# A change to a kernel

A Trainium2 kernel in raw Bass. Each change is traced through the code before it is run; then its result is given, and at the end why.

## The inputs

The reference program's inputs, by name, type and shape:

~~~text
L0_attn_u: float32 [2, 4096, 256]
L0_attn_pre_norm_w: float32 [256]
L0_attn_in_proj_w: float32 [768, 256]
L0_attn_short_w: float32 [768, 1, 3]
L0_attn_short_b: float32 [768]
L0_attn_log_poles: float32 [256, 16, 1]
L0_attn_residues: float32 [256, 16]
L0_attn_D_skip: float32 [256]
L0_attn_out_proj_w: float32 [256, 256]
L0_attn_post_norm_w: float32 [256]
L0_attn_l1_w: float32 [672, 256]
L0_attn_l2_w: float32 [672, 256]
L0_attn_l3_w: float32 [256, 672]
L0_ffn_W1: float32 [1024, 256]
L0_ffn_b1: float32 [1024]
L0_ffn_W2: float32 [256, 1024]
L0_ffn_b2: float32 [256]
L0_ffn_scale: float32 []
~~~

## The kernel

This version passes the check below. Parts that the changes do not touch are left out, as marked.

~~~python
from contextlib import ExitStack
import concourse.bass as bass
from concourse import mybir
ALU = mybir.AluOpType
ACT = mybir.ActivationFunctionType
F32 = mybir.dt.float32
F32R = mybir.dt.float32r
P = 128
B, L, D = 2, 4096, 256
TOKENS = B * L
KB = D // P
STATES = 16
TAPS = 3
ZB = 3 * D // P
CH = P
COLS = TOKENS // CH
BC = L // CH
FF = 672
FULL, REST = FF // P, FF % P
FB = FULL + 1
H = 1024
HB = H // P
EPS_LN, EPS_RMS = 1e-5, 1e-6
TA = 512
CA = TA // P
# ... lines 26 to 30 left out
QUAD = 4
TOEPS_EARLY = 6
TC = 256
CC = TC // P
UC = TOKENS // TC
UCB = UC // B
LORA = 4
def valid(n, units):
    return 0 <= n < units
def wait(eng, sem, value):
    if value > 0:
        eng.wait_ge(sem, value)
# ... lines 43 to 50 left out
def build(nc, x, pre_w, in_w, short_w, short_b, lp_chan, lp_group, lp_flat, res_chan, res_group,
          d_skip, out_w, post_w, l1_w, l2_w, l3_w, w1, b1, w2, b2, scale, out):
    x2_dram = nc.dram_tensor("x2_scratch", (P, KB, TOKENS), F32, kind="Internal").ap()
    taps_dram = nc.dram_tensor("taps_scratch", (D, 2 * CH), F32, kind="Internal").ap()
    toep_dram = nc.dram_tensor("toep_scratch", (GROUPS - TOEPS_EARLY, P, GC, CH), F32, kind="Internal").ap()
    lora_dram = nc.dram_tensor("lora_scratch", (4 * LORA, D), F32, kind="Internal").ap()
# ... lines 57 to 68 left out
        x2s = sb(whole, "x2s", [P, KB, TC])
        x2_in = sem(whole, "x2_in")
        y_first = [sem(whole, f"y_first{i}") for i in range(3)]
        yin = sb(whole, "yin", [P, KB, TC])
        mark = sb(whole, "mark", [P, 1])
        seq = sb(whole, "seq", [P, P, KB, COLS])
# ... lines 75 to 99 left out
def phase_a(nc, whole, sb, ps, sem, v):
    ident, neg_half, seq = v["ident"], v["neg_half"], v["seq"]
    norm_scale, norm_shift = v["norm_scale"], v["norm_shift"]
    x2_dram, taps_dram = v["x2_dram"], v["taps_dram"]
# ... lines 104 to 106 left out
    OVER, SLOTS, XBUFS = TAPS - 1, 4, 3
    ORDER = (2, 4, 3, 5, 0, 1)
    NORMED = {2: (0,), 4: (1,), 5: (2, 3)}
    with ExitStack() as ctx:
# ... lines 111 to 119 left out
        back = sb(ctx, "back", [P, CH])
# ... lines 121 to 124 left out
        xa = sb(ctx, "xa", [P, XBUFS, CA, D])
# ... lines 126 to 133 left out
        zt = [sb(ctx, f"zt_{s}", [P, 2, KB, TA], F32R) for s in "hl"]
# ... lines 135 to 138 left out
        ps_t = [ps(ctx, f"ps_t{b}", [P, TA]) for b in range(KB)]
# ... lines 140 to 148 left out
        S = {n: sem(ctx, "a_" + n) for n in names.split()}
        CHAIN = 9
        x_rows = v["x"].rearrange("(n c p) d -> n p c d", c=CA, p=P)
# ... lines 152 to 160 left out
        def steps():
            return range(-2, UA + 2)
# ... lines 163 to 338 left out
            def turned_high(u, b):
                act.wait_ge(S["zt_done"], KB * u + b + 1)
                wait(act, S["z_mm"], ZB * (u - 1))
                nc.scalar.activation(zt[0][:, u % 2, b], ps_t[b][:], ACT.Copy).then_inc(S["zh_done"], 1)
# ... lines 343 to 394 left out
            def measure(u, c):
                if c == 0:
                    dve.wait_ge(x_in[u % XBUFS], 16 * (u // XBUFS + 1))
                    wait(dve, S["chain"], CHAIN * (u - 2) + 2)
                nc.vector.bn_stats(stats[:, u % 2, c], xa[:, u % XBUFS, c]).then_inc(S["bn_done"], 1)
# ... lines 400 to 413 left out
            def turned_low(u, b):
                dve.wait_ge(S["zh_done"], KB * u + b + 1)
                high = zt[0][:, u % 2, b]
                nc.vector.tensor_tensor(zt[1][:, u % 2, b], ps_t[b][:], high.bitcast(F32), ALU.subtract
                                        ).then_inc(S["zl_done"], 1)
# ... lines 419 to 497 left out
            def keep_running(dst, count):
                for _ in range(count):
                    nc.tensor.transpose(dst, ident[:], ident[:])
# ... lines 501 to 535 left out
def phase_b(nc, sb, ps, sem, v):
    seq, taps_dram = v["seq"], v["taps_dram"]
    lpg, rg, lpb_first, poles_in, bconst = (v[n] for n in "lpg rg lpb_first poles_in bconst".split())
    to_end, ahead, own, later = (v[n] for n in "to_end ahead own later".split())
    TOEPS, HALF = 8, P // 2
# ... lines 541 to 544 left out
    with ExitStack() as ctx:
# ... lines 546 to 745 left out
        def _(pe):
# ... lines 747 to 779 left out
            def from_states(n):
                pe.wait_ge(spread_done, (n + 1) * SIDES)
                pe.wait_ge(scan_done, (n + 1) * SIDES)
                for g in range(n * SIDES, (n + 1) * SIDES):
                    at = g % DEPTH
                    for a in range(2):
                        for r in range(2):
                            rows = slice(r * HALF, (r + 1) * HALF)
# ... lines 788 to 803 left out
def phase_c(nc, sb, ps, sem, v):
    ident, neg_half, seq = v["ident"], v["neg_half"], v["seq"]
# ... lines 806 to 808 left out
    x2_dram, lora_dram, yin = v["x2_dram"], v["lora_dram"], v["yin"]
    FFN_AT, OUT_AT, KEPT = 2, 3, 3
    LAST, HIGHS_FIRST = UC - 1, 6
    PASSES = ((0, 0), (0, 1), (1, 0))
    PASSES_T = ((0, 0), (1, 0), (0, 1))
# ... lines 814 to 823 stand in the diff
                              (("we1_h", [P, KB, H]), ("we2_h", [P, HB, D])))
        with ExitStack() as weights_made:
            base1 = sb(weights_made, "base1", [P, KB, H])
            base2 = sb(weights_made, "base2", [P, HB, D])
# ... lines 828 to 832 left out
        xa = sb(ctx, "xa_c", [P, CC, D])
        xb = sb(ctx, "xb_c", [P, CC, D])
        x2s = v["x2s"]
        yt = [sb(ctx, f"yt_{s}", [P, KB, TC], F32R) for s in "hl"]
        yrow = sb(ctx, "yrow", [P, 2, CC, D])
        rows = sb(ctx, "rows", [P, CC, D])
        zt = [sb(ctx, f"mt_{s}", [P, KB, TC], F32R) for s in "hl"]
        xt = [sb(ctx, f"xt_{s}", [P, KB, TC], F32R) for s in "hl"]
# ... lines 841 to 844 left out
        x1 = sb(ctx, "x1", [P, KEPT, CC, D])
# ... lines 846 to 848 left out
        frow = sb(ctx, "frow", [P, CC, D])
        odd = sb(ctx, "odd", [P, KB, 2 * LORA])
        bn = sb(ctx, "bn", [P, 3, CC, 6])
        mva = sb(ctx, "mva", [P, CC, 2])
        mvx = sb(ctx, "mvx", [P, CC, 2])
        mvf = sb(ctx, "mvf", [P, CC, 2])
        sc = sb(ctx, "sc", [P, 4, CC])
        mean_a = sb(ctx, "mean_a", [P, KEPT, CC])
        shift = sb(ctx, "shift", [P, 3, CC])
        sums = sb(ctx, "sums", [P, CC])
        mark_act = sb(ctx, "mark_act", [P, 1])
        ps_t = ps(ctx, "ps_rt", [P, KB, TC])
        ps_o = ps(ctx, "ps_o", [P, CC, D])
# ... lines 862 to 868 stand in the diff
                   x_scale xn_done xt_mm xh_done xl_done h_mm hid_done hh_even hh_odd hl_done w2_mm f_done
                   f_stat f_var f_scale f_shift f_norm f_bare x_bare out_done lora_out even_in odd_done weight_add
                   weight_high weight_low1 weight_low2"""
        S = {n: sem(ctx, "c_" + n) for n in names.split()}
        S["x2_in"] = v["x2_in"]
        base1_in = [sem(ctx, f"c_base1_in{q}") for q in range(LORA)]
        x_rows = v["x"].rearrange("(n c p) d -> n p c d", c=CC, p=P)
        out_rows = v["out"].rearrange("(n c p) d -> n p c d", c=CC, p=P)
        PIECES = LORA + KB
# ... lines 878 to 888 left out
        def steps():
            return range(-1, UC + OUT_AT)
        def batch_of_rows(n):
            return (n - 1) // UCB if valid(n - 1, UC) and (n - 1) % UCB == 0 else None
        def batch_of_weights(n):
# ... lines 894 to 899 stand in the diff
            def load_base1(made):
                for q in range(LORA):
                    span = slice(q * D, (q + 1) * D)
                    wait(sp, S["h_mm"], HB * (UCB * made - 1) + (q + 1) * D // P)
                    sp.dma_start(base1[:, :, span], v["w1"].rearrange("(k p) h -> p k h", p=P)[:, :, span]
                                 ).then_inc(base1_in[q], 16)
            def load_base2(made):
                wait(sp, S["w2_mm"], UCB * made)
                sp.dma_start(base2[:], v["w2"].rearrange("(m p) o -> p m o", p=P)).then_inc(S["base2_in"], 16)
# ... lines 909 to 921 stand in the diff
                if first is not None:
                    sp.wait_ge(S["weight_add"], ADDS * first + ADDS // 2)
                    load_even(LORA)
                if made is not None:
                    sp.wait_ge(S["xn_done"], CC * n)
                    sp.dma_start(lora_dram, rows[1:1 + 4 * LORA, 0, :]).then_inc(S["lora_out"], 16)
# ... lines 928 to 938 stand in the diff
                        sp.dma_start(out_rows[w][:, c], xa[:, c]).then_inc(S["rows_out"], 16)
                elif valid(w, UC):
                    sp.wait_ge(S["out_done"], w + 1)
# ... lines 942 to 950 stand in the diff
                    load_base2(0)
                    sp.dma_start(b1s[:], v["b1"]).then_inc(S["consts_in"], 16)
                    sp.dma_start(b2s[:], bass.AP(v["b2"].tensor, 0, [[0, P], [1, D]])).then_inc(S["consts_in"], 16)
                    sp.dma_start(scale_s[:], bass.AP(v["scale"].tensor, 0, [[0, P], [1, 1]])
                                 ).then_inc(S["consts_in"], 16)
                elif valid(n + 1, UC):
                    sp.wait_ge(S["x1_done"], CC * (n + 1))
                    sp.dma_start(xb[:], x_rows[n + 1]).then_inc(S["xb_in"], 16)
                if made:
                    load_base2(made)
            sp.wait_ge(S["rows_out"], 16 * (LAST + CC))
# ... lines 962 to 997 left out
        def _(act):
            def high_parts(made, pieces):
                for i in pieces:
                    adds = KB * (i + 1) if i < LORA else LORA * (KB + i - LORA + 1)
                    act.wait_ge(S["weight_add"], ADDS * made + adds)
                    src, high, low = piece(i)
                    nc.scalar.activation(high, src, ACT.Copy).then_inc(S["weight_high"], 1)
            def load_table(function):
                nc.scalar.activation(mark_act[:], neg_half[:, 0, 0:1], function)
            def first_norm(n):
                act.wait_ge(S["xa_in"], 16 * (n + 1))
                for c in range(CC):
                    col = n * CC + c
                    nc.scalar.activation(xa[:, c], xa[:, c], ACT.Identity, scale=ln_scale[:, col:col + 1],
                                         bias=ln_shift[:, col:col + 1]).then_inc(S["xhat_done"], 1)
            def product_high(n, m):
                act.wait_ge(S["prod_done"], FB * n + m + 1)
                if m == 0:
                    wait(act, S["m_mm"], n)
                high, src = product_views(m)[:2]
                nc.scalar.activation(high, src, ACT.Copy).then_inc(S["ph_done"], 1)
            def mlp_gate(n, m):
                act.wait_ge(S["ml_mm"], FB * n + m + 1)
                wait(act, S["prod_done"], FB * n + m - 1)
                rows_of = slice(0, P) if m < FULL else slice(REST, 2 * REST)
                nc.scalar.activation(gate[rows_of, m % 2], ring[m % RING][rows_of, 0],
                                     ACT.Gelu_apprx_tanh).then_inc(S["gate_done"], 1)
            def last_norm(w, c):
                act.wait_ge(S["f_shift"], 3 * (w + 1))
                act.wait_ge(S["f_stat"], 2 * CC * (w + 1))
                nc.scalar.activation(frow[:, c], frow[:, c], ACT.Identity, scale=sc[:, 2, c:c + 1],
                                     bias=shift[:, 2, c:c + 1]).then_inc(S["f_norm"], 1)
            def hidden(h):
# ... lines 1031 to 1033 left out
                for m in range(HB):
                    b = HB * h + m
                    act.wait_ge(S["h_mm"], b + 1)
# ... lines 1037 to 1040 left out
                    wait(act, S["hl_done"], b - HIDS + 1)
                    nc.scalar.activation(hid[:, m % HIDS], block_of, ACT.Gelu,
                                         bias=b1s[:, m:m + 1]).then_inc(S["hid_done"], 1)
# ... lines 1044 to 1095 stand in the diff
                if first is not None:
                    high_parts(first, range(LORA, PIECES))
        @block.vector
        def _(dve):
            def measure(src, kind, stat):
                for c in range(CC):
                    nc.vector.bn_stats(bn[:, kind, c], src[:, c]).then_inc(S[stat], 1)
            def aggregate(kind, mv, stat, var, n):
                aggregate_after(dve, nc.vector, mark[:], S[stat], 2 * CC * n + CC)
                for c in range(CC):
                    nc.vector.bn_aggr(mv[:, c], bn[:, kind, c]).then_inc(S[stat], 1)
                dve.wait_ge(S[stat], 2 * CC * (n + 1))
                nc.vector.tensor_scalar(sc[:, kind], mv[:, :, 1], EPS_LN, None, ALU.add
                                        ).then_inc(S[var], 1)
# ... lines 1110 to 1133 stand in the diff
                wait(dve, S["pl_done"], b - 1)
                if m < FULL:
                    value, gated = ring[m % RING][:, 1], gate[:, m % 2]
                else:
                    value, gated = ring[m % RING][0:REST, 0], gate[REST:2 * REST, m % 2]
# ... lines 1139 to 1144 left out
            def product_low(n, m):
# ... lines 1146 to 1148 left out
                else:
                    dve.wait_ge(S["prod_done"], FB * n + m + 1)
                    nc.vector.tensor_copy(high, src).then_inc(S["high_here"], 1)
                    dve.wait_ge(S["high_here"], (FB - ACT_HIGHS) * n + m - ACT_HIGHS + 1)
                if m == FULL:
                    nc.vector.tensor_copy(pstack[REST:2 * REST], src).then_inc(S["stacked"], 1)
# ... lines 1155 to 1161 stand in the diff
                                            sc[:, 1, c:c + 1], ALU.subtract, ALU.mult
                                            ).then_inc(S["xn_done"], 1)
            def hidden_low(h, m):
                b = HB * h + m
                if m % 2:
                    dve.wait_ge(S["hid_done"], b + 1)
                    if m == 1:
                        wait(dve, S["w2_mm"], h)
                    nc.vector.tensor_copy(ht[0][:, m], hid[:, m % HIDS]).then_inc(S["hh_odd"], 1)
                    dve.wait_ge(S["hh_odd"], HB // 2 * h + m // 2 + 1)
                else:
                    dve.wait_ge(S["hh_even"], HB // 2 * h + m // 2 + 1)
                    dve.wait_ge(S["hid_done"], b + 1)
                split_low(ht[1][:, m], hid[:, m % HIDS], ht[0][:, m], "hl_done")
            def scaled_odd(made):
                dve.wait_ge(S["xl_done"], UCB * made + 1)
                dve.wait_ge(S["consts_in"], 16 * 3)
                cols = [t[:, :, 2:2 + 4 * LORA:2].bitcast(F32) for t in xt]
                nc.vector.tensor_tensor(odd[:], cols[0], cols[1], ALU.add).then_inc(S["odd_done"], 1)
                dve.wait_ge(S["odd_done"], 2 * made + 1)
                nc.vector.tensor_scalar(odd[:], odd[:], scale_s[:, 0:1], None, ALU.mult
                                        ).then_inc(S["odd_done"], 1)
# ... lines 1184 to 1186 left out
            def up_weights(made, q):
                dve.wait_ge(S["odd_done"], 2 * made + 2)
                dve.wait_ge(S["even_in"], 32 * made + 16)
                dve.wait_ge(base1_in[q], 16 * (made + 1))
                for kb in range(KB):
                    add_rank_one(base1[:, kb, q * D:(q + 1) * D], even[:, q], odd[:, kb, q:q + 1])
            def down_weights(made, i):
                dve.wait_ge(S["even_in"], 32 * made + 32)
                dve.wait_ge(S["base2_in"], 16 * (made + 1))
                span = D // LORA
                for q in range(LORA):
                    add_rank_one(piece(i)[0][:, :, q * span:(q + 1) * span],
                                 even[:, q].rearrange("p (a r) -> p r a", r=LORA),
                                 odd[:, i - LORA, LORA + q:LORA + q + 1])
            def low_part(made, i, done):
                dve.wait_ge(S["weight_high"], PIECES * made + i + 1)
                src, high, low = piece(i)
                split_low(low, src, high, done)
# ... lines 1205 to 1216 left out
            def last_chunks(w):
# ... lines 1218 to 1222 left out
                for c, bank in enumerate((ps_w, ps_m)):
# ... lines 1224 to 1238 left out
                    nc.vector.scalar_tensor_tensor(xa[:, c], xa[:, c], sc[:, 2, c:c + 1], kept[:, c],
                                                   ALU.mult, ALU.add).then_inc(S["out_done"], 1)
            def output(w):
# ... lines 1242 to 1250 stand in the diff
                    last_sum(w)
                if valid(n, UC):
# ... lines 1253 to 1259 stand in the diff
                if valid(n, UC):
# ... lines 1261 to 1283 stand in the diff
                if valid(h, UC):
                    for m in range(HB):
                        hidden_low(h, m)
                        if m == 3 and valid(w, UC) and not late(w) and valid(n, UC):
# ... lines 1288 to 1349 stand in the diff
                            pe.wait_ge(*there)
                    mm = nc.tensor.matmul(out, lhs(a, kk), rhs(b, kk), start=(j == 0),
                                          stop=(closed and j == len(todo) - 1))
                return mm
            def chunk(c):
                return slice(c * P, (c + 1) * P)
            def keep_running(count):
                for _ in range(count):
                    nc.tensor.matmul(ps_w[:, 0], wout[0][:, 0, 0:P], wout[0][:, 0], start=True, stop=True)
# ... lines 1359 to 1363 left out
            def mlp_block(n, m):
                if m >= RING:
                    pe.wait_ge(S["prod_done"], FB * n + m - RING + 1)
# ... lines 1367 to 1381 stand in the diff
                mm.then_inc(S["ml_mm"], 1)
            def out_projection(n):
                if n == 0:
                    keep_running(FIRST_OUT[0])
                    pe.wait_ge(v["y_first"][1], 16 * KB * CC)
                    keep_running(FIRST_OUT[1])
                    pe.wait_ge(S["yf_done"], 1)
                    keep_running(FIRST_OUT[2])
                    pe.wait_ge(S["yh_done"], 1)
                else:
                    pe.wait_ge(S["yl_done"], n + 1)
                wait(pe, S["yrow_done"], n)
                for c in range(CC):
                    mm = product(ps_o[:, c], lambda a, kk: yt[a][:, kk, chunk(c)],
                                 lambda b, kk: wout[b][:, kk], KB,
# ... lines 1397 to 1406 stand in the diff
                for c in range(CC):
                    product(ps_m[:, c], lambda a, m: pt[a][:, m, chunk(c)],
                            lambda b, m: wl3[b][:, m], FULL, closed=False)
                    mm = nc.tensor.matmul(ps_m[:, c], pstack[:, chunk(c)], wstack[:],
                                          start=False, stop=True)
                mm.then_inc(S["m_mm"], 1)
            def ffn_up(h, n, first):
                pe.wait_ge(S["xl_done"], h + 1)
                for m in range(HB):
                    if m >= RING:
                        pe.wait_ge(S["hid_done"], HB * h + m - RING + 1)
# ... lines 1418 to 1425 left out
            def ffn_down(h, c):
                bank = ps_m if (h, c) == (LAST, CC - 1) else ps_w
                highs_ready = ()
                if c == 0:
# ... lines 1430 to 1432 left out
                    if behind:
                        highs_ready = ((S["hh_even"], HB // 2 * (h + 1)), (S["hh_odd"], HB // 2 * (h + 1)))
# ... lines 1435 to 1437 left out
                mm = product(bank[:, c], lambda a, m: ht[a][:, m, chunk(c)], lambda b, m: we2[b][:, m], HB,
                             low_ready=(S["hl_done"], HB * (h + 1)) if c == 0 else None, highs_ready=highs_ready)
                if c == CC - 1 or h == LAST:
                    mm.then_inc(S["w2_mm"], 1)
            def turn_scaled(n):
                if n in BEFORE_TURN:
                    counts = BEFORE_TURN[n]
                    keep_running(counts[0])
                    pe.wait_ge(S["yrow_done"], n + 1)
                    keep_running(counts[1])
                    pe.wait_ge(S["squared"], CC * (n + 1))
                    keep_running(counts[2])
                    pe.wait_ge(S["rms_done"], n + 1)
# ... lines 1451 to 1465 stand in the diff
                    for m in range(FB):
                        mlp_block(n, m)
# ... lines 1468 to 1473 stand in the diff
                    ffn_up(h, n, first)
                if valid(u, UC) and not valid(n, UC):
                    turn_second(u)
# ... lines 1477 to 1480 left out
                if valid(h, UC) and not late(h):
                    ffn_down(h, 0)
                if valid(n + 1, UC):
# ... lines 1484 to 1489 stand in the diff
        return np.asarray(inputs["L0_" + name])
    def by_partition(a, p=P):
        a = a.reshape((a.shape[0] // p, p) + a.shape[1:])
# ... lines 1493 to 1532 left out
~~~

## The check

Each version is built for the chip and then run in the instruction-level simulator with its race detector on. The run must end, and the outputs must be finite and agree with the reference within bounds. A version can fail by a data race, a semaphore race, a deadlock, NaN or inf, wrong values, a read of memory that it has not written, or a refusal by the build. The simulator fills memory that was never written with NaN and refuses most reads of bytes that still belong to an earlier tile.

## Change 1, to the kernel above

~~~diff
--- before.py
+++ after.py
@@ -814,10 +814,8 @@
     ACT_HIGHS = FB - 2
     RING = 4
     FIRST_OUT = (14, 5, 3)
-    BEFORE_TURN = {0: (8, 7, 8, 6), 2: (0, 0, 0, 6), 3: (0, 5, 0, 4), 19: (0, 5, 5, 5)}
-    BEFORE_HIGH = {0: 9, 1: 10, 2: 10, 3: 9, 19: 9}
-    BEFORE_LOW = {1: 13, 2: 7, 3: 13, 19: 10}
-    BEFORE_DOWN = {0: (6, 6), 1: (4, 4)}
+    BEFORE_TURN = {0: (8, 7, 8, 6)}
+    LEADS = FFN_AT + 1
     HIDS = 3
     with ExitStack() as ctx:
         we1_high, we2_high = (sb(ctx, name, shape, F32R) for name, shape in
@@ -862,7 +860,7 @@
         ps_m = ps(ctx, "ps_m", [P, CC, D])
         ps_w = ps(ctx, "ps_w", [P, CC, D])
         ring = [ps(ctx, f"ps_ring{i}", [P, 2, TC]) for i in range(RING)]
-        names = """xa_in xb_in rows_out consts_in base2_in y_in yf_done yh_done yl_done o_mm
+        names = """xa_in xb_in rows_out consts_in base2_in y_in y_spare x2_spare yf_done yh_done yl_done o_mm
                    xhat_done yrow_done
                    squared rms_arg rms_done zm_done zt_mm zh_done zl_done ml_mm gate_done prod_done
                    ph_done high_here pl_done stacked m_mm a_done a_stat a_var a_scale a_mean x1_done x_stat x_var
@@ -894,6 +892,17 @@
             return batch_of_rows(n - 1)
         def late(w):
             return valid(w, UC) and w % UCB == 0
+        def leads(n):
+            return 0 <= n < LEADS
+        def turns_last(n):
+            return late(n - FFN_AT)
+        def gated_in(n):
+            unit = n + 2 if leads(n) else n + 1
+            return unit if valid(unit, UC) and n != LEADS - 1 else None
+        def x2_at(n):
+            return x1[:, 1] if n == 1 else x2s[:]
+        def y_at(n):
+            return x1[:, 2] if n == 1 else yin[:]
         block = ctx.enter_context(nc.Block())
         @block.sync
         def _(sp):
@@ -909,13 +918,26 @@
             def load_even(bank):
                 sp.dma_start(even[:], bass.AP(lora_dram.tensor, 2 * bank * D, [[0, P], [2 * D, LORA], [1, D]])
                              ).then_inc(S["even_in"], 16)
-            def load_y(n):
+            def load_y(n, done):
                 for k in range(KB):
                     for c in range(CC):
                         row = k * COLS + n * CC + c
-                        sp.dma_start(yin[:, k, c * CH:(c + 1) * CH],
-                                     seq[row:row + 1].rearrange("p i k c -> p i (k c)")).then_inc(S["y_in"], 16)
+                        sp.dma_start(y_at(n)[:, k, c * CH:(c + 1) * CH],
+                                     seq[row:row + 1].rearrange("p i k c -> p i (k c)")).then_inc(S[done], 16)
+            def load_x2(n, done):
+                sp.dma_start(x2_at(n), x2_dram[:, :, n * TC:(n + 1) * TC]).then_inc(S[done], 16)
+            def load_gated(n):
+                before = n - 1 if n > 2 else 0
+                sp.wait_ge(S["yf_done"], before + 1)
+                load_y(n, "y_in")
+                sp.wait_ge(S["yl_done"], before + 1)
+                load_x2(n, "x2_in")
+            def load_xa(n):
+                sp.wait_ge(S["yrow_done"], n)
+                sp.dma_start(xa[:], x_rows[n]).then_inc(S["xa_in"], 16)
             sp.dma_start(xa[:], x_rows[0]).then_inc(S["xa_in"], 16)
+            load_x2(1, "x2_spare")
+            load_y(1, "y_spare")
             for n in steps():
                 w = n - OUT_AT
                 made, first = batch_of_rows(n), batch_of_weights(n)
@@ -928,11 +950,14 @@
                     sp.wait_ge(S["lora_out"], 16 * (made + 1))
                     wait(sp, S["weight_add"], ADDS * made)
                     load_even(0)
-                if valid(n + 2, UC):
-                    sp.wait_ge(S["yf_done"], n + 2)
-                    load_y(n + 2)
-                    sp.wait_ge(S["yl_done"], n + 2)
-                    sp.dma_start(x2s[:], x2_dram[:, :, (n + 2) * TC:(n + 3) * TC]).then_inc(S["x2_in"], 16)
+                if n < 0:
+                    load_gated(2)
+                if leads(n):
+                    load_xa(n + 2)
+                    if n < LEADS - 1:
+                        load_gated(n + 3)
+                elif n > 0 and valid(n + 2, UC):
+                    load_gated(n + 2)
                 if w == LAST:
                     for c in range(CC):
                         sp.wait_ge(S["out_done"], w + c + 1)
@@ -942,9 +967,8 @@
                     sp.dma_start(out_rows[w], frow[:]).then_inc(S["rows_out"], 16)
                 if made:
                     load_base1(made)
-                if valid(n + 2, UC):
-                    sp.wait_ge(S["yrow_done"], n + 2)
-                    sp.dma_start(xa[:], x_rows[n + 2]).then_inc(S["xa_in"], 16)
+                if not leads(n) and valid(n + 2, UC):
+                    load_xa(n + 2)
                 if n == -1:
                     sp.dma_start(xb[:], x_rows[0]).then_inc(S["xb_in"], 16)
                     load_base1(0)
@@ -1044,52 +1068,81 @@
                     if m == 1:
                         act.wait_ge(S["hid_done"], b)
                         nc.scalar.activation(ht[0][:, 0], hid[:, 0], ACT.Copy).then_inc(S["hh_even"], 1)
+            def second_high(u):
+                act.wait_ge(S["xt_mm"], u + 1)
+                wait(act, S["h_mm"], HB * u)
+                nc.scalar.activation(xt[0][:], ps_t[:], ACT.Copy).then_inc(S["xh_done"], 1)
+            def square_sums(k):
+                act.wait_ge(S["yrow_done"], k + 1)
+                wait(act, S["rms_arg"], k)
+                squares = frow if k <= LEADS else rows
+                for c in range(CC):
+                    nc.scalar.activation(squares[:, c], yrow[:, k % 2, c], ACT.Square,
+                                         accum_out=sums[:, c:c + 1]).then_inc(S["squared"], 1)
+            def scaled_rows(k):
+                if k > 1:
+                    wait(act, S["xt_mm"], k - 2 if k == LEADS else k - 1)
+                if batch_of_rows(k - 1) is not None:
+                    act.wait_ge(S["lora_out"], 16 * (batch_of_rows(k - 1) + 1))
+                act.wait_ge(S["rms_done"], k + 1)
+                for c in range(CC):
+                    nc.scalar.activation(rows[:, c], yrow[:, k % 2, c], ACT.Copy,
+                                         scale=sc[:, 3, c:c + 1]).then_inc(S["zm_done"], 1)
+            def turned_high(k):
+                act.wait_ge(S["zt_mm"], k + 1)
+                wait(act, S["ml_mm"], FB * k)
+                nc.scalar.activation(zt[0][:], ps_t[:], ACT.Copy).then_inc(S["zh_done"], 1)
+            def mlp_gates(n):
+                w, first = n - OUT_AT, batch_of_weights(n)
+                for m in range(FB):
+                    mlp_gate(n, m)
+                    if 0 < m < FB - 1:
+                        product_high(n, m - 1)
+                    if first is not None and m < 2:
+                        high_parts(first, (LORA // 2 + m,))
+                    if m in (2, 3) and valid(w, UC) and not late(w):
+                        last_norm(w, m - 2)
+                    if leads(n):
+                        if m == 1:
+                            square_sums(n + 1)
+                        if m == 2 and n == 1:
+                            second_high(0)
+                        if m == 3:
+                            scaled_rows(n + 1)
             for n in steps():
                 u, h, w = n - 1, n - FFN_AT, n - OUT_AT
                 made, first = batch_of_rows(n), batch_of_weights(n)
-                if valid(n + 1, UC) and n != 0:
+                if valid(n + 1, UC):
                     first_norm(n + 1)
                 if valid(n, UC):
-                    for m in range(FB):
-                        mlp_gate(n, m)
-                        if 0 < m < FB - 1:
-                            product_high(n, m - 1)
-                        if n == 0 and m == 3:
-                            first_norm(n + 1)
-                        if first is not None and m < 2:
-                            high_parts(first, (LORA // 2 + m,))
-                        if m in (2, 3) and valid(w, UC) and not late(w):
-                            last_norm(w, m - 2)
+                    mlp_gates(n)
+                if leads(n):
+                    turned_high(n + 1)
+                elif turns_last(n):
+                    square_sums(n + 1)
+                    scaled_rows(n + 1)
                 if valid(h, UC):
                     load_table(ACT.Gelu)
                     hidden(h)
                 if valid(w, LAST) and (late(w) or not valid(n, UC)):
                     for c in range(CC):
                         last_norm(w, c)
-                if valid(u, UC):
-                    act.wait_ge(S["xt_mm"], u + 1)
-                    wait(act, S["h_mm"], HB * u)
-                    nc.scalar.activation(xt[0][:], ps_t[:], ACT.Copy).then_inc(S["xh_done"], 1)
-                if valid(n + 1, UC):
-                    act.wait_ge(S["yrow_done"], n + 2)
-                    wait(act, S["rms_arg"], n + 1)
-                    wait(act, S["xt_mm"], n)
-                    if made is not None:
-                        act.wait_ge(S["lora_out"], 16 * (made + 1))
-                    for c in range(CC):
-                        nc.scalar.activation(rows[:, c], yrow[:, (n + 1) % 2, c], ACT.Square,
-                                             accum_out=sums[:, c:c + 1]).then_inc(S["squared"], 1)
-                    act.wait_ge(S["rms_done"], n + 2)
-                    for c in range(CC):
-                        nc.scalar.activation(rows[:, c], yrow[:, (n + 1) % 2, c], ACT.Copy,
-                                             scale=sc[:, 3, c:c + 1]).then_inc(S["zm_done"], 1)
-                    if valid(h, UC):
-                        load_table(ACT.Gelu_apprx_tanh)
-                    act.wait_ge(S["zt_mm"], n + 2)
-                    wait(act, S["ml_mm"], FB * (n + 1))
-                    nc.scalar.activation(zt[0][:], ps_t[:], ACT.Copy).then_inc(S["zh_done"], 1)
-                    if not valid(n, UC):
-                        load_table(ACT.Gelu_apprx_tanh)
+                if turns_last(n):
+                    if not leads(n):
+                        turned_high(n + 1)
+                    load_table(ACT.Gelu_apprx_tanh)
+                    second_high(u)
+                elif not leads(n):
+                    if valid(u, UC):
+                        second_high(u)
+                    if valid(n + 1, UC):
+                        square_sums(n + 1)
+                        scaled_rows(n + 1)
+                        if valid(h, UC):
+                            load_table(ACT.Gelu_apprx_tanh)
+                        turned_high(n + 1)
+                        if not valid(n, UC):
+                            load_table(ACT.Gelu_apprx_tanh)
                 if made is not None:
                     wait(act, S["h_mm"], HB * (n - 1))
                     high_parts(made, range(LORA // 2))
@@ -1110,24 +1163,29 @@
             def split_low(low, src, high, done):
                 nc.vector.tensor_tensor(low, src, high.bitcast(F32), ALU.subtract).then_inc(S[done], 1)
             def gate_y(n, part):
+                gated = x2_at(n)
                 if part == 0:
                     if n == 0:
                         dve.wait_ge(v["y_first"][0], 16 * CC)
                         dve.wait_ge(v["y_first"][2], 16 * CC)
                         dve.wait_ge(v["y_first"][1], 16 * KB * CC)
+                        dve.wait_ge(S["x2_in"], 16)
+                    elif n == 1:
+                        dve.wait_ge(S["y_spare"], 16 * KB * CC)
+                        dve.wait_ge(S["x2_spare"], 16)
                     else:
-                        dve.wait_ge(S["y_in"], 16 * KB * CC * n)
-                    dve.wait_ge(S["x2_in"], 16 * (n + 1))
-                    back = yin[:].rearrange("p b (c t) -> p (b c) t", t=CH)[:, :, ::-1]
-                    ordered = x2s[:].rearrange("p b (c t) -> p (b c) t", t=CH)
+                        dve.wait_ge(S["y_in"], 16 * KB * CC * (n - 1))
+                        dve.wait_ge(S["x2_in"], 16 * n)
+                    back = y_at(n).rearrange("p b (c t) -> p (b c) t", t=CH)[:, :, ::-1]
+                    ordered = gated.rearrange("p b (c t) -> p (b c) t", t=CH)
                     nc.vector.tensor_tensor(ordered, back, ordered, ALU.mult).then_inc(S["yf_done"], 1)
                 elif part == 1:
                     dve.wait_ge(S["yf_done"], n + 1)
                     wait(dve, S["o_mm"], n)
-                    nc.vector.tensor_copy(yt[0][:], x2s[:]).then_inc(S["yh_done"], 1)
+                    nc.vector.tensor_copy(yt[0][:], gated).then_inc(S["yh_done"], 1)
                 else:
                     dve.wait_ge(S["yh_done"], n + 1)
-                    split_low(yt[1][:], x2s[:], yt[0][:], "yl_done")
+                    split_low(yt[1][:], gated, yt[0][:], "yl_done")
             def mlp_product(n, m):
                 b = FB * n + m
                 dve.wait_ge(S["gate_done"], b + 1)
@@ -1155,7 +1213,7 @@
                 split_low(low, src, high, "pl_done")
             def second_rows(u):
                 dve.wait_ge(S["x_scale"], u + 1)
-                wait(dve, S["zt_mm"], min(u + 2, UC))
+                wait(dve, S["zt_mm"], min(u + 3 if turns_last(u + 1) else u + 2, UC))
                 wait(dve, S["xt_mm"], u)
                 for c in range(CC):
                     nc.vector.tensor_scalar(rows[:, c], x1[:, u % KEPT, c], mvx[:, c, 0:1],
@@ -1242,9 +1300,105 @@
                 dve.wait_ge(S["f_norm"], CC * (w + 1))
                 nc.vector.tensor_tensor(frow[:], frow[:], x1[:, w % KEPT], ALU.add
                                         ).then_inc(S["out_done"], 1)
-            for n in steps():
+            def second_low(u):
+                dve.wait_ge(S["xh_done"], u + 1)
+                split_low(xt[1][:], ps_t[:], xt[0][:], "xl_done")
+            def row_sum(k):
+                dve.wait_ge(S["xhat_done"], CC * (k + 1))
+                dve.wait_ge(S["o_mm"], k + 1)
+                nc.vector.tensor_tensor(yrow[:, k % 2], ps_o[:], xa[:], ALU.add).then_inc(S["yrow_done"], 1)
+            def mean_square(k):
+                dve.wait_ge(S["squared"], CC * (k + 1))
+                wait(dve, S["zm_done"], CC * k)
+                nc.vector.tensor_scalar(sc[:, 3], sums[:], 1.0 / D, EPS_RMS, ALU.mult, ALU.add
+                                        ).then_inc(S["rms_arg"], 1)
+            def turned_low(k):
+                dve.wait_ge(S["zh_done"], k + 1)
+                split_low(zt[1][:], ps_t[:], zt[0][:], "zl_done")
+            def mlp_sum(n):
+                acc = yrow[:, n % 2]
+                dve.wait_ge(S["m_mm"], n + 1)
+                dve.wait_ge(S["zm_done"], CC * (n + 1))
+                nc.vector.tensor_tensor(acc, ps_m[:], acc, ALU.add).then_inc(S["a_done"], 1)
+                dve.wait_ge(S["a_done"], n + 1)
+                measure(acc, 0, "a_stat")
+                wait(dve, S["a_mean"], n)
+                aggregate(0, mva, "a_stat", "a_var", n)
+            def inner_sum(n):
+                dve.wait_ge(S["a_scale"], n + 1)
+                dve.wait_ge(S["xb_in"], 16 * (n + 1))
+                for c in range(CC):
+                    nc.vector.scalar_tensor_tensor(x1[:, n % KEPT, c], yrow[:, n % 2, c], sc[:, 0, c:c + 1],
+                                                   xb[:, c], ALU.mult, ALU.add).then_inc(S["x1_done"], 1)
+            def inner_statistics(n):
+                dve.wait_ge(S["x1_done"], CC * (n + 1))
+                measure(x1[:, n % KEPT], 1, "x_stat")
+                aggregate(1, mvx, "x_stat", "x_var", n)
+            def opening():
+                for part in range(3):
+                    gate_y(0, part)
+                gate_y(1, 0)
+                row_sum(0)
+                gate_y(1, 1)
+                mean_square(0)
+                gate_y(1, 2)
+                turned_low(0)
+            def leading_step(n):
+                u, h = n - 1, n - FFN_AT
+                made, first, gated = batch_of_rows(n), batch_of_weights(n), gated_in(n)
+                mlp_product(n, 0)
+                if made is not None:
+                    second_rows(u)
+                row_sum(n + 1)
+                if first is not None:
+                    low_part(first, 0, "weight_low1")
+                mlp_product(n, 1)
+                if first is not None:
+                    low_part(first, 1, "weight_low1")
+                if gated is not None:
+                    gate_y(gated, 0)
+                mlp_product(n, 2)
+                if made is not None:
+                    second_low(u)
+                mean_square(n + 1)
+                if first is not None:
+                    low_part(first, 2, "weight_low1")
+                if gated is not None:
+                    gate_y(gated, 1)
+                mlp_product(n, 3)
+                if made is not None:
+                    scaled_odd(made)
+                if first is not None:
+                    low_part(first, 3, "weight_low1")
+                if gated is not None:
+                    gate_y(gated, 2)
+                mlp_product(n, 4)
+                mlp_product(n, 5)
+                turned_low(n + 1)
+                if made is not None:
+                    for q in range(LORA // 2):
+                        up_weights(made, q)
+                if first is not None:
+                    second_rows(u)
+                mlp_sum(n)
+                if made is not None:
+                    up_weights(made, LORA // 2)
+                inner_sum(n)
+                if made is not None:
+                    up_weights(made, LORA // 2 + 1)
+                inner_statistics(n)
+                if first is not None:
+                    for m in range(HB):
+                        hidden_low(h, m)
+                        if m == 3:
+                            down_weights(first, LORA)
+                    down_weights(first, LORA + 1)
+                    second_low(u)
+                    for i in range(LORA, PIECES):
+                        low_part(first, i, "weight_low2")
+            def step(n):
                 u, h, w = n - 1, n - FFN_AT, n - OUT_AT
-                made, first = batch_of_rows(n), batch_of_weights(n)
+                made, first, gated = batch_of_rows(n), batch_of_weights(n), gated_in(n)
                 if w == LAST:
                     last_chunks(w)
                 elif valid(w, UC) and not late(w):
@@ -1253,7 +1407,7 @@
                     mlp_product(n, 0)
                 if valid(w, LAST) and not late(w):
                     last_variance(w)
-                if valid(u, UC):
+                if valid(u, UC) and not turns_last(n):
                     second_rows(u)
                 if first is not None:
                     low_part(first, 0, "weight_low1")
@@ -1261,23 +1415,26 @@
                     mlp_product(n, 1)
                 if first is not None:
                     low_part(first, 1, "weight_low1")
-                if valid(n + 1, UC):
-                    gate_y(n + 1, 0)
+                if gated is not None:
+                    gate_y(gated, 0)
                 if valid(n, UC):
                     mlp_product(n, 2)
                 if first is not None:
                     low_part(first, 2, "weight_low1")
-                if valid(n + 1, UC):
-                    gate_y(n + 1, 1)
+                if gated is not None:
+                    gate_y(gated, 1)
                 if valid(n, UC):
                     mlp_product(n, 3)
                 if first is not None:
                     low_part(first, 3, "weight_low1")
-                if valid(n + 1, UC):
-                    gate_y(n + 1, 2)
+                if gated is not None:
+                    gate_y(gated, 2)
                 if valid(n, UC):
                     mlp_product(n, 4)
                     mlp_product(n, 5)
+                if turns_last(n):
+                    row_sum(n + 1)
+                    mean_square(n + 1)
                 if late(w):
                     last_sum(w)
                     last_variance(w)
@@ -1288,62 +1445,52 @@
                             output(w)
                 if valid(w, LAST) and (late(w) or not valid(n, UC)):
                     output(w)
-                if valid(u, UC):
-                    dve.wait_ge(S["xh_done"], u + 1)
-                    split_low(xt[1][:], ps_t[:], xt[0][:], "xl_done")
-                    if made is not None:
-                        scaled_odd(made)
-                if valid(n + 1, UC):
-                    dve.wait_ge(S["xhat_done"], CC * (n + 2))
-                    dve.wait_ge(S["o_mm"], n + 2)
-                    nc.vector.tensor_tensor(yrow[:, (n + 1) % 2], ps_o[:], xa[:], ALU.add
-                                            ).then_inc(S["yrow_done"], 1)
-                    dve.wait_ge(S["squared"], CC * (n + 2))
-                    wait(dve, S["zm_done"], CC * (n + 1))
-                    nc.vector.tensor_scalar(sc[:, 3], sums[:], 1.0 / D, EPS_RMS, ALU.mult, ALU.add
-                                            ).then_inc(S["rms_arg"], 1)
+                if turns_last(n):
+                    turned_low(n + 1)
+                    second_rows(u)
+                else:
+                    if valid(u, UC):
+                        second_low(u)
+                        if made is not None:
+                            scaled_odd(made)
+                    if valid(n + 1, UC):
+                        row_sum(n + 1)
+                        mean_square(n + 1)
                 if made is not None:
                     for q in range(LORA // 2):
                         up_weights(made, q)
                 if first is not None:
                     down_weights(first, LORA)
                 if valid(n, UC):
-                    acc = yrow[:, n % 2]
-                    dve.wait_ge(S["m_mm"], n + 1)
-                    dve.wait_ge(S["zm_done"], CC * (n + 1))
-                    nc.vector.tensor_tensor(acc, ps_m[:], acc, ALU.add).then_inc(S["a_done"], 1)
-                    dve.wait_ge(S["a_done"], n + 1)
-                    measure(acc, 0, "a_stat")
-                    wait(dve, S["a_mean"], n)
-                    aggregate(0, mva, "a_stat", "a_var", n)
-                    dve.wait_ge(S["a_scale"], n + 1)
-                    dve.wait_ge(S["xb_in"], 16 * (n + 1))
-                    for c in range(CC):
-                        nc.vector.scalar_tensor_tensor(x1[:, n % KEPT, c], acc[:, c], sc[:, 0, c:c + 1],
-                                                       xb[:, c], ALU.mult, ALU.add).then_inc(S["x1_done"], 1)
-                if valid(n + 1, UC):
-                    dve.wait_ge(S["zh_done"], n + 2)
-                    split_low(zt[1][:], ps_t[:], zt[0][:], "zl_done")
+                    mlp_sum(n)
+                    inner_sum(n)
+                if valid(n + 1, UC) and not turns_last(n):
+                    turned_low(n + 1)
+                if turns_last(n):
+                    second_low(u)
                 if made is not None:
                     for q in range(LORA // 2, LORA):
                         up_weights(made, q)
                 if first is not None:
                     down_weights(first, LORA + 1)
                 if valid(n, UC):
-                    dve.wait_ge(S["x1_done"], CC * (n + 1))
-                    measure(x1[:, n % KEPT], 1, "x_stat")
-                    aggregate(1, mvx, "x_stat", "x_var", n)
+                    inner_statistics(n)
                 if first is not None:
                     for i in range(LORA, PIECES):
                         low_part(first, i, "weight_low2")
+            for n in steps():
+                if n < 0:
+                    opening()
+                elif leads(n):
+                    leading_step(n)
+                else:
+                    step(n)
         @block.tensor
         def _(pe):
-            def product(out, lhs, rhs, blocks, closed=True, passes=PASSES, low_ready=None,
-                        filler=0, highs_ready=()):
+            def product(out, lhs, rhs, blocks, closed=True, passes=PASSES, low_ready=None, highs_ready=()):
                 todo = [(a, b, kk) for a, b in passes for kk in range(blocks)]
                 for j, (a, b, kk) in enumerate(todo):
                     if low_ready and j == len(todo) - blocks:
-                        keep_running(filler)
                         pe.wait_ge(*low_ready)
                     if j == HIGHS_FIRST:
                         for there in highs_ready:
@@ -1367,15 +1514,13 @@
                 else:
                     wait(pe, S["hid_done"], HB * (n - FFN_AT) - (1 if m == 0 else 0))
                 if m == 0:
-                    keep_running(BEFORE_HIGH.get(n, 0))
                     pe.wait_ge(S["zh_done"], n + 1)
                 bank = ring[m % RING]
                 if m < FULL:
                     for side, w in enumerate((wl1, wl2)):
                         mm = product(bank[:, side], lambda a, kk: w[a][:, kk, m * P:(m + 1) * P],
                                      lambda b, kk: zt[b][:, kk], KB, passes=PASSES_T,
-                                     low_ready=(S["zl_done"], n + 1) if m == side == 0 else None,
-                                     filler=BEFORE_LOW.get(n, 0))
+                                     low_ready=(S["zl_done"], n + 1) if m == side == 0 else None)
                 else:
                     mm = product(bank[0:2 * REST, 0], lambda a, kk: wrest[a][:, kk],
                                  lambda b, kk: zt[b][:, kk], KB)
@@ -1397,10 +1542,6 @@
                                  low_ready=(S["yl_done"], n + 1) if n == c == 0 else None)
                 mm.then_inc(S["o_mm"], 1)
             def mlp_down(n):
-                if n in BEFORE_DOWN:
-                    keep_running(BEFORE_DOWN[n][0])
-                    pe.wait_ge(S["pl_done"], FB * n + FB - 1)
-                    keep_running(BEFORE_DOWN[n][1])
                 pe.wait_ge(S["pl_done"], FB * (n + 1))
                 pe.wait_ge(S["stacked"], n + 1)
                 wait(pe, S["a_done"], n)
@@ -1451,15 +1592,32 @@
                     keep_running(counts[3])
                 pe.wait_ge(S["zm_done"], CC * (n + 1))
                 if n > 1:
-                    pe.wait_ge(S["xl_done"], n - 1)
+                    wait(pe, S["xl_done"], n - 2 if turns_last(n - 1) else n - 1)
                 wait(pe, S["zl_done"], n)
                 transpose_unit(ps_t, rows).then_inc(S["zt_mm"], 1)
             def turn_second(u):
                 pe.wait_ge(S["xn_done"], CC * (u + 1))
-                pe.wait_ge(S["zl_done"], min(u + 2, UC))
+                pe.wait_ge(S["zl_done"], min(u + 3 if turns_last(u + 1) else u + 2, UC))
                 wait(pe, S["xl_done"], u)
                 transpose_unit(ps_t, rows).then_inc(S["xt_mm"], 1)
-            for n in steps():
+            def opening():
+                out_projection(0)
+                turn_scaled(0)
+                out_projection(1)
+            def leading_step(n):
+                h = n - FFN_AT
+                for m in range(FB):
+                    if n == 1 and m == 3:
+                        turn_second(0)
+                    mlp_block(n, m)
+                turn_scaled(n + 1)
+                if gated_in(n) is not None:
+                    out_projection(gated_in(n))
+                mlp_down(n)
+                if valid(h, UC):
+                    ffn_up(h, n, batch_of_weights(n))
+                    turn_second(n - 1)
+            def step(n):
                 u, h = n - 1, n - FFN_AT
                 first = batch_of_weights(n)
                 if valid(n, UC):
@@ -1468,6 +1626,13 @@
                 if late(h - 1):
                     for c in range(CC):
                         ffn_down(h - 1, c)
+                if turns_last(n):
+                    out_projection(n + 1)
+                    ffn_up(h, n, first)
+                    turn_scaled(n + 1)
+                    mlp_down(n)
+                    turn_second(u)
+                    return
                 if valid(u, UC) and valid(n, UC):
                     turn_second(u)
                 if valid(h, UC):
@@ -1484,6 +1649,13 @@
                     turn_scaled(n + 1)
                 if valid(h, UC) and not late(h):
                     ffn_down(h, 1)
+            for n in steps():
+                if n < 0:
+                    opening()
+                elif leads(n):
+                    leading_step(n)
+                else:
+                    step(n)
 def arrays(inputs):
     import numpy as np
     def get(name):
~~~

### Trace

1. Hunks in order.
 - Constants: the filler tables shrink to `BEFORE_TURN = {0: ...}`, and `LEADS = FFN_AT + 1` = 3 appears.
 - Semaphores: `y_spare` and `x2_spare` are added.
 - Helpers: `leads`, `turns_last`, `gated_in`, `x2_at` and `y_at` are added. Unit 1 borrows x1[:, 1] and x1[:, 2].
 - SP: `load_y`, `load_x2`, `load_gated` and `load_xa` are rescheduled for y_in, x2_in and xa_in.
 - ACT: `square_sums` (frow or rows), `scaled_rows` (rows), `turned_high` and `second_high` (ps_t into zt and xt) are moved for leading steps and for `turns_last` steps.
 - DVE: `gate_y` gets new counts, the wait in `second_rows` changes, and `opening`, `leading_step` and `step` are added.
 - PE: fillers and the `pl_done` pre-wait are removed, the waits of `turn_scaled` and `turn_second` change, and three step forms are used.

2. Constants by hand. TOKENS = 8192, UC = 32, UCB = 16, and steps run from -1 to 34. `late` holds for 0 and 16, so `turns_last` holds for n = 2 and n = 18. `leads` holds for n = 0, 1, 2. `made` exists at n = 1 and 17, `first` at n = 2 and 18. `gated_in` gives 0→2, 1→3, 2→None, 3→4, 18→19. Units 0 and 1 are gated in `opening`, so each unit is gated exactly once.

3. Do the load counts match? `load_gated(2)` at n = -1 waits yf_done ≥ 1 and then yl_done ≥ 1. y_in reaches 16·4 = 64, and x2_in goes from 16 to 32. `gate_y(2)` waits y_in 64 and x2_in 32. `load_gated(3)` at n = 0 waits yf_done ≥ 3, and `load_gated(4)` at n = 1 waits yf_done ≥ 4. Nothing loads at n = 2, and unit 5 loads at n = 3. Unit 4 is gated at n = 3 with y_in 192 and x2_in 64. The counts agree, and yin is not overwritten before the reverse multiply has read it.

4. Is the borrowed x1 memory safe? x1[:, 1] and x1[:, 2] have shape [P, 2, 256], the same as [P, KB, TC]. They are filled under `x2_spare` 16 and `y_spare` 64, both waited in `gate_y(1, 0)`. `inner_sum(1)` and `inner_sum(2)` write those slots later on DVE. By then out_projection(1) had been fed by yl_done ≥ 2. No unordered access shows here.

5. xa: `load_xa(1)` at n = -1 waits yrow_done ≥ 1, and units 2, 3 and 4 load at n = 0, 1 and 2 with yrow_done ≥ 2, 3 and 4. `row_sum(n + 1)` supplies each within the same step. SP does not block a producer.

6. First trip. PE runs out_projection(0), turn_scaled(0), out_projection(1). The last needs yl_done ≥ 2 and yrow_done ≥ 1. DVE issues gate_y(1, 0), row_sum(0), gate_y(1, 1), mean_square(0), gate_y(1, 2), turned_low(0). ACT at n = -1 takes the `elif not leads(n)` path and supplies squared, zm_done and zh_done. This closes. The Pool lines that turn rms_arg into rms_done are left out, but DVE's rms_arg, a_var, x_var order within a step is kept.

7. rows at n = 1. `second_rows(0)` waits zt_mm ≥ 2. PE runs `turn_second(0)` before block 3, giving xt_mm = 1. ACT `second_high(0)` follows gate 2, and `scaled_rows(2)` waits xt_mm ≥ 1 and lora_out ≥ 16. `turn_scaled(2)` waits xl_done ≥ 1, which DVE `second_low(0)` supplies after product 2. All are satisfiable.

8. rows at n = 2, a turns-last step. PE order is blocks, turn_scaled(3), mlp_down(2), ffn_up(0), turn_second(1). So scaled rows 3 come before second rows 1. `scaled_rows(3)` uses `k - 2 if k == LEADS else k - 1`, that is xt_mm ≥ 1, already met. `second_rows(1)` waits zt_mm ≥ 1 + 3 = 4, and turn_second(1) waits zl_done ≥ 4. turn_scaled(3) waits xl_done ≥ 1. The reordering is consistent here. Overwriting scaled rows 2 is safe because ACT already waited zt_mm ≥ 3 in `turned_high(2)`.

9. Ring reuse with the changed order: mlp_block(1, 0) has no positive hid_done wait, but mlp_down(0) on the same PE queue waited pl_done ≥ 6, so banks 0 and 1 are drained. The removed pre-wait at `FB * n + FB - 1` is implied by `FB * (n + 1)`.

10. Ordinary trip n = 3: PE `turn_second(2)` brings xt_mm to 3 before turn_scaled(4). `scaled_rows(4)` waits xt_mm ≥ 3. Good. At n = 17 turn_second(16) brings xt_mm to 17, and `scaled_rows(18)` waits xt_mm ≥ 17. Good.

11. The other turns-last step, n = 18, u = 17. Does it have the same exemption as n = 2? PE: blocks, `out_projection(n + 1)`, `ffn_up(h, n, first)`, `turn_scaled(n + 1)`, `mlp_down(n)`, `turn_second(u)`, return. turn_scaled(19) waits `S["zm_done"], CC * (n + 1)` = 40. The first 38 come from units 0 to 18, so the last two must come from `scaled_rows(19)`.
 ACT at n = 18 takes `elif turns_last(n)`, runs `square_sums(19)` and then `scaled_rows(19)`. Here k = 19 and LEADS = 3, so the condition fails and the wait is xt_mm ≥ k - 1 = 18.

12. Who brings xt_mm to 18? Each `turn_second(u)` adds one, u = 0 to 16 give 17, and the 18th is `turn_second(17)`. Its only call at this point stands after turn_scaled(19) on the same PE queue. Nothing else increments xt_mm. So ACT waits for turn_second(17), which stands on PE behind turn_scaled(19) and its wait for zm_done 40, and zm_done needs ACT.
 DVE cannot break it either: `second_rows(17)` waits zt_mm ≥ 20, which is turn_scaled(19) itself, and turn_second(17) needs its xn_done. The neighbouring waits (`turns_last(n - 1)`, `turns_last(u + 1)`) do cover 18; only this one is keyed to `k == LEADS`.

13. Can anything let ACT skip that wait? `if k > 1` is true and 18 is positive, so the wait is issued. PE issues its queue in order, so no schedule escapes.

14. Weighing. The left-out Pool and ffn_up lines could hide a lesser fault, but none appeared in steps -1 to 17. The cycle at n = 18 between xt_mm ≥ 18 on ACT and zm_done ≥ 40 on PE is certain on every schedule. The forecast is that the run stalls there and is reported as a deadlock.

Verdict before the run: it deadlocks (chance of passing: 3 in 100).

### Result

The version failed with a data race.

~~~text
RaceCondition: Single-core race (core 0)
WRITE(rows) without proper synchronization with prior op READ(rows) that updates c_lora_out to 32, but this WRITE only waited on c_lora_out >= 16. The prior op is SDMA packets on HWDGE queue of SP (qSPDynamicHW) engines 0,1,2,3,4,5,6,7,8,9,10,11,12,13,14,15 (#257 on engine 0).
Prior Instruction I-4800 :  SP DMACopy wait:S[c_xn_done]>=34 out=[dt.float32@lora_scratch_set:[[256, 16], [1, 256]]] in=[dt.float32@rows_set+512:[[512, 16], [1, 256]]] queue=qSPDynamicHW mode=Copy oob_is_err=True cce_op=AluOpType.bypass single_packet=False ant_dge_precooked=True  update:S[c_lora_out]+=16
Current Instruction I-6971 : ACT Activation wait:S[c_rms_arg]>=18 out=[dt.float32@rows_set:[[512, 128], [1, 256]], dt.float32@sums_set:[[2, 128], [1, 1]]] in=[dt.float32@yrow_set:[[1024, 128], [1, 256]], 0, 1, 0] func=ActivationFunctionType.Square  update:S[c_squared]++1
~~~

## Trying a fix

The message: an SP DMA reads `rows` into lora_scratch and raises c_lora_out to 32; the ACT Square, waiting rms_arg ≥ 18, writes `rows` having seen only c_lora_out ≥ 16. The DMA's own wait, xn_done ≥ 34, is 2·17, so n = 17, made = 1. There `square_sums(18)` chooses `rows`, since 18 > LEADS, but the change left the lora_out wait in `scaled_rows`, after the squares. The old code waited before both. A repair must wait lora_out 32 before the squares that use `rows`; k = 2 squares into `frow` and keeps its later wait. The same helper holds the deadlock of steps 11 to 13: `k == LEADS` exempts unit 3 but not unit 19, whose wait must be xt_mm ≥ 17. `turns_last(k - 1)` covers both.

~~~diff
--- before.py
+++ after.py
@@ -1077,4 +1077,6 @@
                 wait(act, S["rms_arg"], k)
                 squares = frow if k <= LEADS else rows
+                if k > LEADS and batch_of_rows(k - 1) is not None:
+                    act.wait_ge(S["lora_out"], 16 * (batch_of_rows(k - 1) + 1))
                 for c in range(CC):
                     nc.scalar.activation(squares[:, c], yrow[:, k % 2, c], ACT.Square,
@@ -1082,5 +1084,5 @@
             def scaled_rows(k):
                 if k > 1:
-                    wait(act, S["xt_mm"], k - 2 if k == LEADS else k - 1)
+                    wait(act, S["xt_mm"], k - 2 if turns_last(k - 1) else k - 1)
                 if batch_of_rows(k - 1) is not None:
                     act.wait_ge(S["lora_out"], 16 * (batch_of_rows(k - 1) + 1))
~~~

The squares of unit 18 now follow the full lora_out count of 32, which SP reaches after `second_rows(16)` without needing them. At n = 18, xt_mm ≥ 17 is already met, so zm_done reaches 40 and `turn_scaled(19)` can run; `second_rows(17)` still waits zt_mm ≥ 20, so the scaled rows stay intact. No memory is added. The remaining risk is a later fault that the early stop hid, likely in the left-out Pool or weight-update lines at n = 18. Chance of passing: 87 in 100.

The patched version passed the check.

The run confirms that the patched version, not run on a chip, has neither the reported race nor a stall at n = 18. The added `lora_out` wait cures the race and gives up only the overlap of the squares of unit 18 with the DMA. For that unit the later wait in `scaled_rows` is now redundant; waiting just before the call of `square_sums` would serve too. Neither hunk was tested alone.

## Why change 1 failed

The Trainium skill's page "DMA: Bandwidth & Descriptors" gives the completion semaphore as the ordering a kernel author has. An engine's write over bytes that an earlier DMA reads must therefore be ordered after that DMA's completion, here by its full count. Before the change, one pair of waits stood ahead of both uses of `rows`. The deadlock follows from another rule: a wait must not ask for a count whose producer stands, on another queue, behind a wait that only later instructions of this engine can satisfy.

On a chip the squares could reach the scratch and corrupt the second batch's weights; how often was not run.

The trace in hindsight. Step 10 stopped short. The counts it gives are right: "At n = 17 turn_second(16) brings xt_mm to 17, and `scaled_rows(18)` waits xt_mm ≥ 17. Good." It passed over `square_sums(18)`, which writes `rows` first. `xt_mm` itself was covered there, since `second_high(16)` waits for 17; `lora_out` was not. Step 7 treated `lora_out` only for k = 2, where `frow` takes the squares.

Steps 11 to 13 hold: the deadlock follows from the code, but the race stopped the run one step of the loop earlier, so it was never reported. The patched version asks for 17 there and passed. Step 14's "none appeared in steps -1 to 17" passes over the race, which stands at n = 17 in printed lines, and its forecast of a reported deadlock was wrong because it named the later of two faults.

To carry over. When a block with waits at its head is split into helpers, list every write to the guarded buffer in each helper, scratch outputs of an accumulating activation included, and check that the first of them is still ordered after the DMA's completion in every step that has such a DMA. A fault found at a later step does not clear the earlier ones.
